# A change to a kernel

A Trainium2 kernel in raw Bass. Each change is traced through the code before it is run; then its result is given, and at the end why.

## The kernel

This version passes the check below. Parts that the changes do not touch are left out, as marked.

~~~python
from contextlib import ExitStack
import concourse.bass as bass
from concourse import mybir
F32 = mybir.dt.float32
BF16 = mybir.dt.bfloat16
U8 = mybir.dt.uint8
U32 = mybir.dt.uint32
ALU = mybir.AluOpType
ACT = mybir.ActivationFunctionType
AX = mybir.AxisListType
B = 16
T = 128
# ... lines 13 to 19 stand in the diff
H3, D3 = 8, 16
E0, F0 = 8, 64
F1 = 512
# ... lines 23 to 40 left out
def build_kernel(nc, a, out, scratch_q, scratch_k):
    ctx = ExitStack()
    with ctx:
        def sb(name, shape, dt=F32):
            return ctx.enter_context(nc.sbuf_tensor(name, shape, dt))
        def sem(name):
            return ctx.enter_context(nc.semaphore(name))
        bank = [ctx.enter_context(nc.psum_tensor(f"bank{i}", [P, 512], F32)) for i in range(8)]
        bank_bf = [b[:, :].bitcast(BF16) for b in bank]
# ... lines 50 to 57 left out
        ident = keep("ident", a["c_ident"], [P, P], group=loads_ln)
# ... lines 59 to 63 left out
        bias_cols = keep("bias_cols", a["bias_cols"], [P, 6], group=loads_products)
        iota8 = keep("iota8", a["c_iota8"], [P, E0])
        gs_w = keep("gs_w", a["gate_shared"], [P, E0 + 2 * F0])
# ... lines 67 to 72 left out
        b31 = keep("b31", a["L3_ffn_b1"].partition_broadcast(P), [P, F1])
# ... lines 74 to 76 left out
        x_sb = sb("x_sb", [P, B, D])
# ... lines 78 to 80 left out
        ident_bf = sb("ident_bf", [P, P], BF16)
        neg_ident = sb("neg_ident", [P, P], BF16)
        sel = sb("sel_bf", [P, H1 * T], BF16)
        ones = sb("ones", [P, P])
# ... lines 85 to 88 left out
        wgu1_q = sb("wgu1_q", [P, 2, F1], BF16)
        wd1_q = sb("wd1_q", [P, 4, D], BF16)
        w2_q = sb("w2_q", [P, D], BF16)
        w31_q = sb("w31_q", [P, F1], BF16)
        w32_q = sb("w32_q", [P, 4, D], BF16)
        w_stats = sb("w_stats", [P, 8])
        w_all = sb("w_all", [P, 8])
        w_scale = sb("w_scale", [P, 16])
        ctx_slot = sb("ctx_slot", [P, SLOTS, T])
        stats = sb("stats", [P, SLOTS, 16])
        xn = sb("xn", [P, SLOTS, D])
        xn_t = sb("xn_t", [P, SLOTS, T])
# ... lines 101 to 105 left out
        q_parts = sb("q_parts", [P, SLOTS, 3, T], BF16)
        resid = sb("resid", [P, SLOTS, 3, T])
# ... lines 108 to 112 left out
        probs = sb("probs", [P, 4, 512])
        rec = sb("rec", [P, SLOTS, H1])
        att = sb("att", [P, SLOTS, 512])
        att_t = sb("att_t", [P, SLOTS, 512])
# ... lines 117 to 120 left out
        yq = sb("yq", [P, SLOTS, D], BF16)
        yq_t = sb("yq_t", [P, SLOTS, T], BF16)
        hq = sb("hq", [P, SLOTS, F1], BF16)
        hq_t = att[:, :, 0:F1 // 2].bitcast(BF16)
        hid = sb("hid", [P, SLOTS, 576])
        gated = sb("gated", [P, SLOTS, 576])
        q0, k0 = hid, gated
        hs_t = sb("hs_t", [F0, SLOTS, T])
# ... lines 129 to 131 left out
        small = sb("small", [P, SLOTS, 12, 32])
        top = sb("top", [P, SLOTS, 8], U32)
        from_x = resid[:, :, :, :].rearrange("p s l k -> p s (l k)")[:, :, 0:E0 + 2 * F0]
# ... lines 135 to 144 stand in the diff
        maxima8 = small[:, :, :, :].rearrange("p s i n -> p (s i n)")[:, B * 16:B * 16 + B // GROUP]
        yq8 = probs[:, :, :].rearrange("p s w -> p (s w)").bitcast(BF16)[:, 0:B * D]
        yq8 = yq8.rearrange("p (g w) -> p g w", w=GROUP * D)
        yt8 = hq_t
        gs4 = sb("gs4", [P, 2, N4])
        y2 = v1[:, :, :, :].rearrange("p b h d -> p (b h d)")[:, 0:B * D].rearrange("p (b d) -> p b d", d=D)
        in_k = k_stack[:, :, :, :].rearrange("p s h k -> p (s h k)").bitcast(F32)
        in_q = q_stack[:, :, :, :].rearrange("p s h k -> p (s h k)").bitcast(F32)
# ... lines 153 to 159 left out
        wq_nat = hq[:, 0:3, :].rearrange("p g (c n) -> p g c n", n=P)
# ... lines 161 to 164 left out
        def wait(eng, s, value):
# ... lines 166 to 172 stand in the diff
                for j in range(SLOTS):
# ... lines 174 to 181 stand in the diff
        x_done = sem("x_done")
        n_loads, n_later, n_ln, n_products = len(loads), len(later), len(loads_ln), len(loads_products)
        def sems(prefix, names):
            return Semaphores(sem, prefix, names.split())
# ... lines 186 to 192 stand in the diff
        L0x = sems("l0x", "k_ps k v_ps v vv_ps vv kk_ps kk_h kk_r kk_parts")
        F = [sems(f"f{i}", "xn yT_ps yT g_ps u_ps s_ps sg h hh hT_ps hT hs o_ps "
# ... lines 195 to 213 left out
        def slot_count(layer, c):
            if layer == 0:
                return 16 * (c + 1)
# ... lines 217 to 224 stand in the diff
        @block.sync
        def _(sp):
# ... lines 227 to 249 left out
            for s in range(SLOTS):
                sp.wait_ge(k_saved[s], K_SAVES * 16 * B // SLOTS)
            for layer in range(1, 4):
# ... lines 253 to 259 stand in the diff
                    if not on(k, 0):
# ... lines 261 to 281 left out
            sp.wait_ge(loaded, 16 * (n_loads + 1))
        @block.tensor
        def _(pe):
# ... lines 285 to 301 stand in the diff
                    for u in range(2):
# ... lines 303 to 344 left out
            def values(sm, layer, U, n, s, u, b):
                pe.wait_ge(sm["p"], n + 1)
                if layer == 0:
                    wait(pe, sm["att"], n - 1)
                    for j in range(UNIT):
                        last = mm(bank[4 + u % 2][:, j * (D0 + 1):(j + 1) * (D0 + 1)],
                                  probs[:, (s * U + u) % 4, j * T:(j + 1) * T], v0[:, s, 2 * j + u, :],
                                  start=True, stop=True, skip_group_check=True)
# ... lines 353 to 358 stand in the diff
                if layer == 3:
# ... lines 360 to 369 left out
            def attention_step(layer):
# ... lines 371 to 373 left out
                def step(t, k, c):
                    sA, sM, sP, sD = (k % SLOTS), (k - 2) % SLOTS, (k - 3) % SLOTS, (k - 4) % SLOTS
# ... lines 376 to 384 stand in the diff
                                pe.wait_ge(sm["attT"], t - 3)
                            else:
                                wait(pe, L0x["v"], t)
                        tr(dst[:, 0:T], xn[:, sA, :], ident[:, :]).then_inc(ln["xnT_ps"], 1)
# ... lines 389 to 398 stand in the diff
                        scores(sm, layer, n, sM, u)
                    def shift_turn():
# ... lines 401 to 412 stand in the diff
                        values(sm, layer, U, (t - 3) * U + u, sP, u, t - 3)
                    def out_turn():
# ... lines 415 to 420 left out
                        else:
                            pe.wait_ge(sm["ot"], t - 3)
# ... lines 423 to 428 stand in the diff
                            last.then_inc(sm["oq_ps"], 1)
                    def att_turn():
                        pe.wait_ge(sm["att"], t - 3)
                        tr(bank[5][:, 0:P], att_t[:, sD, 0:P], ident[:, :]).then_inc(sm["attT_ps"], 1)
                    def out_project():
                        if layer == 1:
# ... lines 435 to 441 stand in the diff
# ... lines 442 to 527 left out
            def ffn1_step():
# ... lines 529 to 545 stand in the diff
                        wait(pe, f["h"], t - 2)
                        mm(gb[:, :], yq_t[:, s1, :], wgu1_q[:, 0, :], start=True, stop=True).then_inc(f["g_ps"], 1)
                        mm(ub[:, :], yq_t[:, s1, :], wgu1_q[:, 1, :], start=True, stop=True).then_inc(f["u_ps"], 1)
                    if on(k, 3):
# ... lines 550 to 556 stand in the diff
            def ffn0_step():
# ... lines 558 to 575 stand in the diff
                        mm(ub[:, :], y, wu0[:, :], start=True, stop=True).then_inc(f["u_ps"], 1)
                    if on(k, 3):
                        pe.wait_ge(f["hh"], t - 2)
# ... lines 579 to 599 stand in the diff
                def products(g):
# ... lines 601 to 607 stand in the diff
                    pe.wait_ge(f["xn"], g + 1)
                    wait(pe, f["yT"], g - 1)
                    for j in range(GROUP):
                        last = tr(bank_bf[g % 2][:, j * P:(j + 1) * P], yq8[:, g, j * D:(j + 1) * D], ident_bf[:, :])
# ... lines 612 to 664 stand in the diff
                d = {0: D0, 1: D1, 2: D1, 3: D3}[layer]
                def step(t, k, c):
# ... lines 667 to 698 left out
                    def xn_turned():
                        if on(k, 0):
                            wait(act, sm["q_ps"], t - 3)
# ... lines 702 to 708 stand in the diff
                        if layer == 0:
                            wait(act, sm["s"], (t - 3) * U)
                            act.wait_ge(sm["q_ps"], t + 1)
                            activation(q0[:, sA, 0:512], bank[7][:, :], ACT.Copy).then_inc(sm["q_h"], 1)
                            return
# ... lines 714 to 720 stand in the diff
                        activation(att[:, sD, 0:U * T], bank[4][:, 0:U * T], ACT.Copy).then_inc(sm["ot"], 1)
# ... lines 722 to 756 left out
            def ffn1_step():
# ... lines 758 to 770 stand in the diff
                                   ).then_inc(f["sg"], 1)
                return step
            def ffn0_step():
                f = F[0]
                def step(t, k, c):
# ... lines 776 to 809 stand in the diff
                        act.drain()
# ... lines 811 to 824 stand in the diff
            tt = nc.gpsimd.tensor_tensor
# ... lines 826 to 883 left out
            def ffn1_step():
                f = F[1]
                def step(t, k, c):
# ... lines 887 to 894 stand in the diff
                        pool.wait_ge(f["hf"], t)
                        tt(a_, a_, b_, ALU.add)
                        pool.drain()
                        tt(a_, a_, b_, ALU.subtract)
                        pool.drain()
                        tt(blocks(dst4[:, s1, cols], n), blocks(a_, n), per_block(sc, n), ALU.mult
                           ).then_inc(f["hh"], 1)
                        pool.drain()
                    if k < B + 2:
                        cols, _, n, (_, _, _, rs) = live4(k, s0)
                        pool.wait_ge(f["e"], t + 1)
                        tt(blocks(a4[:, cols], n), blocks(src4[:, k % 2, cols], n), per_block(rs, n), ALU.mult
                           ).then_inc(f["pw"], 1)
                return step
            def ffn0_step():
                f = F[0]
                def step(t, k, c):
                    s1, s2 = (k - 1) % SLOTS, (k - 2) % SLOTS
                    if on(k, 0):
                        rstd(1, t, k)
                    if on(k, 1):
                        pool.wait_ge(f["e"], 2 * t)
                        tt(small[:, s1, 2, 0:E0], euler[:, :], small[:, s1, 1, 0:E0], ALU.pow).then_inc(f["pw"], 1)
                    if on(k, 2):
                        pool.wait_ge(f["h"], 2 * (t - 1))
                        experts = hid[:, s2, 0:F1].rearrange("p (e f) -> p e f", e=E0)
                        tt(experts, experts,
                           small[:, s2, 8, 0:E0].rearrange("p (e o) -> p e o", o=1).to_broadcast([P, E0, F0]),
                           ALU.mult).then_inc(f["hh"], 1)
                return step
# ... lines 925 to 934 left out
            def ffn3_step():
                f = F[3]
                def step(t, k, c):
                    s0, s2 = k % SLOTS, (k - 2) % SLOTS
                    def col(s, i):
                        return stats[:, s, i:i + 1]
                    if on(k, 0):
                        rstd(7, t, k)
                        pool.drain()
                        tt(col(s0, 10), col(s0, 7), col(s0, 9), ALU.mult)
                        tt(y2[:, t, :], x_sb[:, t, :], bias_rows[:, B32, :], ALU.add)
                        pool.drain()
                        tt(col(s0, 10), col(s0, 10), col(s0, 9), ALU.mult)
                        pool.drain()
                        tt(col(s0, 10), col(s0, 10), rms_eps[:, :], ALU.add)
                        pool.drain()
                        tt(col(s0, 11), col(s0, 10), half_neg[:, :], ALU.pow).then_inc(f["fx"], 1)
                    if on(k, 2):
                        pool.wait_ge(f["sg"], t - 1)
                        tt(col(s2, 13), col(s2, 12), inv_f1[:, :], ALU.mult)
                        pool.drain()
                        tt(col(s2, 13), col(s2, 13), rms_eps[:, :], ALU.add)
                        pool.drain()
                        tt(col(s2, 14), col(s2, 13), half_neg[:, :], ALU.pow).then_inc(f["pw"], 1)
# ... lines 959 to 968 stand in the diff
            pipeline(pool, attention_step(2), 0, first=EARLY)
# ... lines 970 to 973 left out
        def _(dve):
# ... lines 975 to 1021 left out
                dve.sem_inc(prep["bf"], 1)
# ... lines 1023 to 1031 left out
                dve.sem_inc(prep["stats"], 1)
# ... lines 1033 to 1100 left out
            def residual(t4, psum, s, scale=None, half=0):
                x = x_sb[:, t4, :]
                if scale is None:
                    tt(x, psum, x, ALU.add).then_inc(x_done, 1)
                else:
                    stt(x, psum, scale, x, ALU.mult, ALU.add).then_inc(x_done, 1)
            def attention_step(layer):
# ... lines 1108 to 1110 left out
                def step(t, k, c):
# ... lines 1112 to 1119 left out
                    def xn_ready():
                        if on(k, 0):
# ... lines 1122 to 1124 left out
                            normalize(2 * layer, t, k, xn[:, sA, :]).then_inc(ln["xn"], 1)
                    def q_rest():
# ... lines 1127 to 1133 stand in the diff
                            drain()
# ... lines 1135 to 1235 left out
            def ffn1_step():
                f = F[1]
                gs, gs_up = gs4[:, 0, :], gs4[:, 1, :]
                def step(t, k, c):
# ... lines 1240 to 1248 left out
                    if 1 <= k < B + 3:
                        dve.wait_ge(f["pw"], t)
# ... lines 1251 to 1257 stand in the diff
                            ).then_inc(f["h"], 1)
                    if on(k, 0):
                        normalize(3, t, k, src[:, Y])
                    if k < B + 2:
                        drain()
                        cols, bs, n, tiles = live4(k, s0)
# ... lines 1264 to 1270 stand in the diff
                def step(t, k, c):
# ... lines 1272 to 1277 left out
                    if on(k, 0):
# ... lines 1279 to 1285 stand in the diff
                    if G1:
                        dve.wait_ge(f["s_ps"], t)
# ... lines 1288 to 1294 stand in the diff
                    drain()
# ... lines 1296 to 1300 left out
                    if G1:
# ... lines 1302 to 1308 stand in the diff
                        nc.vector.max(best, probs2)
# ... lines 1310 to 1317 left out
                        drain()
# ... lines 1319 to 1325 stand in the diff
                return step
            def seqs(g):
                return slice(g * GROUP, (g + 1) * GROUP)
            def flat(ap):
                return ap.rearrange("p b d -> p (b d)")
# ... lines 1331 to 1345 left out
            def ffn2_head(g, k, c):
                group_stats(g)
                if g:
                    group_normalized(g - 1)
            def ffn2(early):
                f = F[2]
                groups = B // GROUP
                def quantized(g):
                    quantize8(flat(y2[:, seqs(g), :]), yq8[:, g, :], w_scale[:, 12:13]).then_inc(f["xn"], 1)
# ... lines 1355 to 1365 stand in the diff
                dve.wait_ge(S2L["all"], 1)
# ... lines 1367 to 1374 left out
                for g in range(groups):
                    drain()
# ... lines 1377 to 1384 stand in the diff
                    s0, s1, s2, s3, s4 = [(k - i) % SLOTS for i in range(5)]
# ... lines 1386 to 1392 left out
                    if on(k, 0):
# ... lines 1394 to 1400 stand in the diff
                        reduce(small[:, s3, 2, 2:3], hid[:, s3, 0:F1], AX.X, ALU.max, apply_absolute_value=True)
# ... lines 1402 to 1419 left out
                    for src, rms, w_inv, cols, work, dst, name in rows:
# ... lines 1421 to 1427 stand in the diff
                        drain()
                        reduce(small[:, s0, 1, 2:3], xn[:, s0, :], AX.X, ALU.max, apply_absolute_value=True)
# ... lines 1430 to 1444 stand in the diff
    import concourse.bacc as bacc
# ... lines 1446 to 1480 left out
    t["c_ident"] = np.eye(P, dtype=np.float32)
# ... lines 1482 to 1488 stand in the diff
# ... lines 1489 to 1495 left out
~~~

## The check

Each version is built for the chip and then run in the instruction-level simulator with its race detector on. The run must end, and the outputs must be finite and agree with the reference within bounds. A version can fail by a data race, a semaphore race, a deadlock, NaN or inf, wrong values, a read of memory that it has not written, or a refusal by the build. The simulator fills memory that was never written with NaN and refuses most reads of bytes that still belong to an earlier tile.

## Change 1, to the kernel above

~~~diff
--- before.py
+++ after.py
@@ -13,7 +13,7 @@
 D = 128
 P = 128
 SLOTS = 4
-EARLY = 2
+EARLY = SLOTS
 LN_EPS = 1e-5
 H0, D0 = 8, 64
 H1, D1 = 16, 8
@@ -135,10 +135,9 @@
         W4, N4 = F1 + D, (F1 + D) // BLK
         HID, Y = slice(0, F1), slice(F1, W4)
         src4 = v0[:, :, :, :].rearrange("p s h d -> p (s h d)")[:, 0:2 * W4].rearrange("p (s w) -> p s w", s=2)
-        dst4 = probs[:, :, :].rearrange("p s w -> p (s w)").bitcast(BF16)[:, 0:SLOTS * W4]
-        dst4 = dst4.rearrange("p (s w) -> p s w", s=SLOTS)
-        work4 = att_t[:, :, :].rearrange("p s w -> p (s w)")
-        a4, b4 = work4[:, 0:W4], work4[:, W4:2 * W4]
+        dst4 = sb("dst4", [P, SLOTS, W4], BF16)
+        work4 = sb("work4", [P, 2, W4])
+        a4, b4 = work4[:, 0, :], work4[:, 1, :]
         small4 = small[:, :, :, :].rearrange("p s i n -> p s (i n)")
         GROUP = 4
         stats8 = small[:, :, :, :].rearrange("p s i n -> p (s i n)")[:, 0:B * 16].rearrange("p (b i) -> p b i", i=16)
@@ -166,7 +165,7 @@
             if isinstance(value, int) and value <= 0:
                 return
             eng.wait_ge(s, value)
-        def pipeline(eng, step, last, first=0, early=None, after=0):
+        def pipeline(eng, step, last, first=0, early=None):
             for t in range(first, SLOTS):
                 step(t, t, 0)
             with eng.Fori(0, B // SLOTS - 1) as i:
@@ -174,8 +173,8 @@
                     step(i * SLOTS + (SLOTS + j), SLOTS + j, i + 1)
             for t in range(B, B + last):
                 step(t, t, t // SLOTS)
-                if early and 0 <= t - B - after < EARLY:
-                    early(t - B - after, t - B - after, 0)
+                if early:
+                    early(t - B, t - B, 0)
         loaded, loaded_later = sem("loaded"), sem("loaded_later")
         loaded_ln, loaded_products = sem("loaded_ln"), sem("loaded_products")
         ln_var, ln_rstd = sem("ln_var"), sem("ln_rstd")
@@ -186,7 +185,8 @@
         slot_loaded = [sem(f"slot_loaded{i}") for i in range(SLOTS)]
         q_saved = [sem(f"q_saved{i}") for i in range(SLOTS)]
         k_saved = [sem(f"k_saved{i}") for i in range(SLOTS)]
-        prep = sems("prep", "ones bf stats all scales quant tr_ps tr zero")
+        prep = sems("prep", "ones bf stats all scales quant tr_ps tr")
+        zeroed = sem("zeroed")
         S = [sems(f"l{i}", "q_ps q_h q_r parts s mx sh shT_ps shT ex "
                            "st p v av ot oq_ps att attT_ps attT o_ps") for i in range(4)]
         ln = sems("ln", "xn xnT_ps xnT")
@@ -217,8 +217,11 @@
             return 16 * (B // SLOTS) + PER_SEQ * (B // SLOTS) * (layer - 1) + PER_SEQ * (c + 1)
         def q_saved_count(layer, c):
             return 16 * Q_SAVES * ((B // SLOTS) * (layer - 1) + c + 1)
-        def q_bank(k):
-            return bank[2] if k < EARLY else bank[6]
+        q_bank = bank[6]
+        up_down = [(bank[0], bank[1]), (bank[2], bank[3])]
+        turned, hidden_t, out_bank = bank[6], bank[4], bank[5]
+        def routing(k):
+            return bank[6] if k < SLOTS else bank[7]
         def turn_before(c, k, d):
             return c + (k - d) // SLOTS - k // SLOTS
         block = ctx.enter_context(nc.Block())
@@ -253,7 +256,10 @@
                 H, d = (H1, D1) if layer < 3 else (H3, D3)
                 sm = S[layer]
                 if layer == 1:
-                    sp.wait_ge(prep["zero"], 1)
+                    sp.wait_ge(prep["scales"], 1)
+                    for stack in (in_k, in_q):
+                        sp.dma_start(stack[6 * D1:P, :], a["c_zero"].partition_broadcast(P - 6 * D1)
+                                     ).then_inc(zeroed, 16)
                 if layer > 1:
                     sp.wait_ge(S[layer - 1]["st"], B * H1 // UNIT)
                 def stacks(t, k, c):
@@ -285,17 +291,15 @@
             mm, tr = nc.tensor.matmul, nc.tensor.transpose
             pe.wait_ge(loaded_ln, 16 * n_ln)
             pe.wait_ge(prep["ones"], 1)
-            def turn_weights():
+            def turn_weights(g):
                 pe.wait_ge(prep["bf"], 1)
                 pe.wait_ge(prep["quant"], 1)
-                pe.wait_ge(L0x["kk_r"], 3 * B)
-                for g in range(3):
-                    if g >= 1:
-                        pe.wait_ge(prep["tr"], g)
-                    for c in range(4):
-                        last = tr(bank_bf[6][:, c * P:(c + 1) * P], wq_nat[:, g, c, :], ident_bf[:, :])
-                    last.then_inc(prep["tr_ps"], 1)
-                pe.wait_ge(prep["tr"], 3)
+                pe.wait_ge(F[0]["e"], 2 * B)
+                if g >= 1:
+                    pe.wait_ge(prep["tr"], g)
+                for c in range(4):
+                    last = tr(bank_bf[7][:, c * P:(c + 1) * P], wq_nat[:, g, c, :], ident_bf[:, :])
+                last.then_inc(prep["tr_ps"], 1)
             def scores0(sm, n, s):
                 wait(pe, sm["ex"], 2 * n)
                 for j in range(UNIT):
@@ -353,6 +357,8 @@
                     last.then_inc(sm["av"], 1)
                     return
                 if u == 0:
+                    if isinstance(b, int) and b == 0 and layer < 3:
+                        pe.wait_ge(F[layer - 1]["hT"], B)
                     wait(pe, sm["ot"], b)
                     pe.wait_ge(sm["v"], b + 1)
                 cols = slice(u * T, (u + 1) * T)
@@ -376,9 +382,9 @@
                     def turn_xn():
                         pe.wait_ge(ln["xn"], layer * B + t + 1)
                         if layer:
-                            dst = q_bank(k)
+                            dst = q_bank
                             if k == 0 and layer < 3:
-                                pe.wait_ge(F[layer - 1]["h"], 2 * (B - 1) if layer == 1 else B - 1)
+                                pe.wait_ge(F[layer - 1]["yT"], B)
                         else:
                             dst = bank[7]
                             if on(k, 4):
@@ -389,10 +395,15 @@
                     def query():
                         pe.wait_ge(ln["xnT"], layer * B + t + 1)
                         wait(pe, sm["q_r"], t)
-                        mm(q_bank(k)[:, 0:T], wq, xn_t[:, sA, :], start=True, stop=True).then_inc(sm["q_ps"], 1)
+                        mm(q_bank[:, 0:T], wq, xn_t[:, sA, :], start=True, stop=True).then_inc(sm["q_ps"], 1)
                     def M(u):
                         n = (t - 2) * U + u
                         if u == 0 and layer:
+                            if k == 2 and layer == 1:
+                                pe.wait_ge(zeroed, 32)
+                                pe.wait_ge(F[0]["h"], 2 * (B - 1))
+                            if k == 2 and layer == 2:
+                                pe.wait_ge(F[1]["h"], B - 1)
                             pe.wait_ge(slot_loaded[sM], slot_count(layer, turn_before(c, k, 2)))
                             if layer == 2:
                                 pe.wait_ge(sm["v"], t - 1)
@@ -401,12 +412,18 @@
                         if layer < 3:
                             pe.wait_ge(sm["sh"], t - 1)
                             wait(pe, sm["shT"], t - 2)
+                            if k == 2 and layer == 1:
+                                pe.wait_ge(prep["tr"], 3)
                             tr(bank_bf[7][0:2 * H1, 0:P], shift[:, sM, 0:2 * H1], ident_bf[:, :]
                                ).then_inc(sm["shT_ps"], 1)
                     def ST(u):
                         if layer < 3 and u == 0:
+                            if k == 3:
+                                pe.wait_ge(F[layer - 1]["h"], 2 * B if layer == 1 else B)
                             pe.wait_ge(sm["shT"], t - 2)
                         if layer == 3 and u == 0:
+                            if k == 3:
+                                pe.wait_ge(x_done, 6 * B)
                             pe.wait_ge(slot_loaded[sP], slot_count(layer, turn_before(c, k, 3)))
                         scores_t(sm, layer, (t - 3) * U + u, sP, u)
                     def AV(u):
@@ -423,6 +440,8 @@
                             if layer == 2:
                                 wait(pe, x_done, 4 * B + t - 4)
                             else:
+                                if k == 4:
+                                    pe.wait_ge(x_done, 2 * B)
                                 wait(pe, sm["att"], t - 4)
                             for j in range(4):
                                 last = tr(bank[5][:, j * P:(j + 1) * P], att[:, sD, j * P:(j + 1) * P], ident[:, :])
@@ -435,7 +454,7 @@
                             return
                         if layer == 3:
                             pe.wait_ge(sm["ot"], t - 3)
-                            wait(pe, x_done, 6 * B + t - 4)
+                            pe.wait_ge(x_done, 6 * B + t - 4)
                             for u in range(U):
                                 last = mm(bank[5][:, 0:D], att[:, sD, u * P:(u + 1) * P], wo3[:, u, :],
                                           start=u == 0, stop=u == U - 1, skip_group_check=True)
@@ -529,17 +548,22 @@
                 f = F[1]
                 def step(t, k, c):
                     s1, s3 = (k - 1) % SLOTS, (k - 3) % SLOTS
-                    gb, ub = bank[2 + 2 * (s1 % 2)], bank[3 + 2 * (s1 % 2)]
+                    gb, ub = up_down[s1 % 2]
                     if k == 1:
+                        pe.wait_ge(S[1]["q_r"], B)
                         pe.wait_ge(S[1]["mx"], 4 * B)
+                    if k == 2:
                         pe.wait_ge(S[1]["p"], 4 * B)
+                    if k == 3:
+                        pe.wait_ge(S[1]["ot"], B)
+                        pe.wait_ge(S[1]["att"], B)
                     if on(k, 1) or on(k, 3):
                         pe.wait_ge(f["hh"], t)
                     if on(k, 1):
-                        tr(bank_bf[0][:, 0:P], dst4[:, s1, Y], ident_bf[:, :]).then_inc(f["yT_ps"], 1)
+                        tr(bank_bf[6][:, 0:P], dst4[:, s1, Y], ident_bf[:, :]).then_inc(f["yT_ps"], 1)
                     if on(k, 3):
                         for j in range(4):
-                            last = tr(bank_bf[6][:, j * P:(j + 1) * P], dst4[:, s1, j * P:(j + 1) * P], ident_bf[:, :])
+                            last = tr(bank_bf[4][:, j * P:(j + 1) * P], dst4[:, s1, j * P:(j + 1) * P], ident_bf[:, :])
                         last.then_inc(f["hT_ps"], 1)
                     if on(k, 1):
                         pe.wait_ge(f["yT"], t)
@@ -550,7 +574,7 @@
                         pe.wait_ge(f["hT"], t - 2)
                         wait(pe, x_done, 3 * B + t - 3)
                         for j in range(4):
-                            last = mm(bank[7][:, 128:256], hq_t[:, s3, j * P:(j + 1) * P], wd1_q[:, j, :],
+                            last = mm(out_bank[:, 128:256], hq_t[:, s3, j * P:(j + 1) * P], wd1_q[:, j, :],
                                       start=j == 0, stop=j == 3)
                         last.then_inc(f["o_ps"], 1)
                 return step
@@ -558,18 +582,22 @@
                 f = F[0]
                 def step(t, k, c):
                     s0, s1, s3 = k % SLOTS, (k - 1) % SLOTS, (k - 3) % SLOTS
-                    gb, ub = bank[2 + 2 * (s1 % 2)], bank[3 + 2 * (s1 % 2)]
+                    gb, ub = up_down[s1 % 2]
                     if k == 0:
                         pe.wait_ge(loaded_later, 16 * n_later)
+                        pe.wait_ge(L0x["kk_r"], 3 * B)
+                    if k == 1:
                         pe.wait_ge(S[0]["ex"], 2 * B)
-                    if k == 1:
+                    if k == 2:
                         pe.wait_ge(S[0]["p"], 2 * B)
+                    if k == 3:
+                        pe.wait_ge(S[0]["att"], 2 * B)
                     if on(k, 2):
                         wait(pe, f["e"], 2 * t - 3)
                     if on(k, 1):
                         pe.wait_ge(f["yT"], t)
                         y = xn_t[:, s1, :]
-                        mm(bank[1][:, 0:136], y, gs_w[:, :], start=True, stop=True).then_inc(f["s_ps"], 1)
+                        mm(routing(k)[:, 0:136], y, gs_w[:, :], start=True, stop=True).then_inc(f["s_ps"], 1)
                         wait(pe, f["sg"], t - 2)
                         mm(gb[:, :], y, wg0[:, :], start=True, stop=True).then_inc(f["g_ps"], 1)
                         wait(pe, f["h"], 2 * (t - 2))
@@ -579,21 +607,25 @@
                         wait(pe, x_done, B + t - 3)
                         wait(pe, f["hT"], t - 3)
                         for j in range(4):
-                            tr(bank[6][:, j * P:(j + 1) * P], hid[:, s3, j * P:(j + 1) * P], ident[:, :])
-                        tr(bank[7][0:F0, 256:256 + P], hid[:, s3, 512:576], ident[:, :]).then_inc(f["hT_ps"], 1)
+                            tr(hidden_t[:, j * P:(j + 1) * P], hid[:, s3, j * P:(j + 1) * P], ident[:, :])
+                        tr(out_bank[0:F0, 256:256 + P], hid[:, s3, 512:576], ident[:, :]).then_inc(f["hT_ps"], 1)
                     if on(k, 0):
                         pe.wait_ge(f["xn"], t + 1)
                         wait(pe, f["yT"], t)
-                        tr(bank[0][:, 0:P], xn[:, s0, :], ident[:, :]).then_inc(f["yT_ps"], 1)
+                        if 1 <= k <= SLOTS:
+                            pe.wait_ge(f["e"], 2 * min(k, SLOTS - 1) - 1)
+                        tr(turned[:, 0:P], xn[:, s0, :], ident[:, :]).then_inc(f["yT_ps"], 1)
                     if on(k, 3):
                         pe.wait_ge(f["hs"], t - 2)
                         pe.wait_ge(f["hT"], t - 2)
-                        o = bank[7][:, 128:256]
+                        o = out_bank[:, 128:256]
                         mm(o, hs_t[:, s3, :], sd0[:, :], start=True, stop=False, skip_group_check=True)
                         for j in range(4):
                             last = mm(o, att_t[:, s3, j * P:(j + 1) * P], wd0[:, j, :], start=False,
                                       stop=j == 3, skip_group_check=True)
                         last.then_inc(f["o_ps"], 1)
+                    if B <= k < B + 3:
+                        turn_weights(k - B)
                 return step
             def ffn2(early):
                 f = F[2]
@@ -601,7 +633,7 @@
                     pe.wait_ge(f["yT"], g + 1)
                     wait(pe, x_done, 5 * B + (g - 1) * GROUP)
                     for j in range(GROUP):
-                        last = mm(bank[6 + g % 2][:, j * D:(j + 1) * D], yt8[:, g, j * T:(j + 1) * T], w2_q[:, :],
+                        last = mm(bank[2 + g % 2][:, j * D:(j + 1) * D], yt8[:, g, j * T:(j + 1) * T], w2_q[:, :],
                                   start=True, stop=True)
                     last.then_inc(f["o_ps"], 1)
                 for g in range(B // GROUP):
@@ -612,53 +644,56 @@
                     last.then_inc(f["yT_ps"], 1)
                     if g:
                         products(g - 1)
-                    if 0 <= g - 2 < EARLY:
+                    if g >= 2:
                         early(g - 2, g - 2, 0)
                 products(B // GROUP - 1)
+                for t in range(B // GROUP - 2, EARLY):
+                    early(t, t, 0)
             def ffn3_step():
                 f = F[3]
                 def step(t, k, c):
                     s1, s3 = (k - 1) % SLOTS, (k - 3) % SLOTS
                     if k == 1:
-                        pe.wait_ge(S[3]["p"], 2 * B)
+                        pe.wait_ge(S[3]["q_r"], B)
+                    if k == 3:
+                        pe.wait_ge(S[3]["ot"], B)
+                        pe.wait_ge(x_done, 7 * B)
                     if on(k, 1):
                         pe.wait_ge(f["xn"], t)
-                        tr(bank_bf[0][:, 0:P], yq[:, s1, :], ident_bf[:, :]).then_inc(f["yT_ps"], 1)
+                        tr(bank_bf[6][:, 0:P], yq[:, s1, :], ident_bf[:, :]).then_inc(f["yT_ps"], 1)
                     if on(k, 3):
                         pe.wait_ge(f["hh"], t - 2)
                         for j in range(4):
-                            last = tr(bank_bf[6][:, j * P:(j + 1) * P], hq[:, s3, j * P:(j + 1) * P], ident_bf[:, :])
+                            last = tr(bank_bf[4][:, j * P:(j + 1) * P], hq[:, s3, j * P:(j + 1) * P], ident_bf[:, :])
                         last.then_inc(f["hT_ps"], 1)
                     if on(k, 1):
                         pe.wait_ge(f["yT"], t)
                         wait(pe, f["h"], t - 2)
-                        mm(bank[2 + s1 % 2][:, :], yq_t[:, s1, :], w31_q[:, :], start=True, stop=True
+                        mm(bank[s1 % 2][:, :], yq_t[:, s1, :], w31_q[:, :], start=True, stop=True
                            ).then_inc(f["g_ps"], 1)
                     if on(k, 3):
                         pe.wait_ge(f["hT"], t - 2)
                         wait(pe, x_done, 7 * B + t - 3)
                         for j in range(4):
-                            last = mm(bank[7][:, 128:256], hq_t[:, s3, j * P:(j + 1) * P], w32_q[:, j, :],
+                            last = mm(out_bank[:, 128:256], hq_t[:, s3, j * P:(j + 1) * P], w32_q[:, j, :],
                                       start=j == 0, stop=j == 3)
                         last.then_inc(f["o_ps"], 1)
                 return step
-            pipeline(pe, attention_step(0), 4, early=ffn0_step(), after=2)
-            turn_weights()
+            pipeline(pe, attention_step(0), 4, early=ffn0_step())
             pipeline(pe, ffn0_step(), 4, first=EARLY, early=attention_step(1))
-            pipeline(pe, attention_step(1), 4, first=EARLY, early=ffn1_step(), after=2)
+            pipeline(pe, attention_step(1), 4, first=EARLY, early=ffn1_step())
             pipeline(pe, ffn1_step(), 4, first=EARLY, early=attention_step(2))
             pipeline(pe, attention_step(2), 4, first=EARLY)
             ffn2(attention_step(3))
-            pipeline(pe, attention_step(3), 4, first=EARLY, early=ffn3_step(), after=2)
+            pipeline(pe, attention_step(3), 4, first=EARLY, early=ffn3_step())
             pipeline(pe, ffn3_step(), 4, first=EARLY)
         @block.scalar
         def _(act):
             activation = nc.scalar.activation
-            def turned_weights():
-                for g in range(3):
-                    act.wait_ge(prep["tr_ps"], g + 1)
-                    dst = wd1_q[:, :, :].rearrange("p c n -> p (c n)") if g == 2 else wgu1_q[:, g, :]
-                    activation(dst, bank_bf[6][:, 0:F1], ACT.Copy).then_inc(prep["tr"], 1)
+            def turned_weights(g):
+                act.wait_ge(prep["tr_ps"], g + 1)
+                dst = wd1_q[:, :, :].rearrange("p c n -> p (c n)") if g == 2 else wgu1_q[:, g, :]
+                activation(dst, bank_bf[7][:, 0:F1], ACT.Copy).then_inc(prep["tr"], 1)
             def attention_step(layer):
                 sm = S[layer]
                 U = (H0 if layer in (0, 3) else H1) // UNIT
@@ -702,7 +737,7 @@
                             act.wait_ge(ln["xnT_ps"], layer * B + t + 1)
                             if layer == 1 and k == 0:
                                 act.wait_ge(F[0]["u_ps"], B)
-                            activation(xn_t[:, sA, :], (q_bank(k) if layer else bank[7])[:, 0:T], ACT.Copy).then_inc(ln["xnT"], 1)
+                            activation(xn_t[:, sA, :], (q_bank if layer else bank[7])[:, 0:T], ACT.Copy).then_inc(ln["xnT"], 1)
                     def query():
                         if not on(k, 0):
                             return
@@ -714,7 +749,7 @@
                         if layer > 1 or not isinstance(c, int) or c > 0:
                             act.wait_ge(q_saved[sA], q_saved_count(layer, c) - 16 * Q_SAVES)
                         act.wait_ge(sm["q_ps"], t + 1)
-                        activation(q_parts[:, sA, 0, :], q_bank(k)[:, 0:T], ACT.Identity,
+                        activation(q_parts[:, sA, 0, :], q_bank[:, 0:T], ACT.Identity,
                                    bias=bias_cols[:, layer - 1:layer]).then_inc(sm["q_h"], 1)
                     if layer and on(k, 4):
                         act.wait_ge(sm["av"], (t - 3) * U)
@@ -758,13 +793,13 @@
                 f = F[1]
                 def step(t, k, c):
                     s1, s3 = (k - 1) % SLOTS, (k - 3) % SLOTS
-                    gb = bank[2 + 2 * (s1 % 2)]
+                    gb = up_down[s1 % 2][0]
                     if on(k, 1):
                         act.wait_ge(f["yT_ps"], t)
-                        activation(yq_t[:, s1, :], bank_bf[0][:, 0:P], ACT.Copy).then_inc(f["yT"], 1)
+                        activation(yq_t[:, s1, :], bank_bf[6][:, 0:P], ACT.Copy).then_inc(f["yT"], 1)
                     if on(k, 3):
                         act.wait_ge(f["hT_ps"], t - 2)
-                        activation(hq_t[:, s3, :], bank_bf[6][:, 0:F1], ACT.Copy).then_inc(f["hT"], 1)
+                        activation(hq_t[:, s3, :], bank_bf[4][:, 0:F1], ACT.Copy).then_inc(f["hT"], 1)
                     if on(k, 1):
                         act.wait_ge(f["g_ps"], t)
                         activation(gated[:, s1, 0:F1], gb[:, :], ACT.Silu, scale=w_scale[:, 5:6]
@@ -776,34 +811,38 @@
                     s0, s1, s3 = k % SLOTS, (k - 1) % SLOTS, (k - 3) % SLOTS
                     if on(k, 3):
                         act.wait_ge(f["hT_ps"], t - 2)
-                        activation(att_t[:, s3, :], bank[6][:, :], ACT.Copy).then_inc(f["hT"], 1)
+                        activation(att_t[:, s3, :], hidden_t[:, :], ACT.Copy).then_inc(f["hT"], 1)
                     if on(k, 1):
                         act.wait_ge(f["g_ps"], t)
-                        activation(gated[:, s1, 0:F1], bank[2 + 2 * (s1 % 2)][:, :], ACT.Silu)
+                        activation(gated[:, s1, 0:F1], up_down[s1 % 2][0][:, :], ACT.Silu)
                         act.wait_ge(f["e"], 2 * t - 1)
                         activation(gated[:, s1, F1:F1 + F0], from_x[:, s1, 8:8 + F0], ACT.Silu).then_inc(f["sg"], 1)
                     if on(k, 0):
                         act.wait_ge(f["yT_ps"], t + 1)
                         wait(act, f["u_ps"], t - 3)
-                        activation(xn_t[:, s0, :], bank[0][:, 0:P], ACT.Copy).then_inc(f["yT"], 1)
+                        activation(xn_t[:, s0, :], turned[:, 0:P], ACT.Copy).then_inc(f["yT"], 1)
+                    if B <= k < B + 3:
+                        turned_weights(k - B)
                 return step
             def ffn2(early):
                 f = F[2]
                 for g in range(B // GROUP):
                     act.wait_ge(f["yT_ps"], g + 1)
                     activation(yt8[:, g, :], bank_bf[g % 2][:, 0:GROUP * T], ACT.Copy).then_inc(f["yT"], 1)
-                    if 0 <= g - 2 < EARLY:
+                    if g >= 2:
                         early(g - 2, g - 2, 0)
+                for t in range(B // GROUP - 2, EARLY):
+                    early(t, t, 0)
             def ffn3_step():
                 f = F[3]
                 def step(t, k, c):
                     s1, s2, s3 = (k - 1) % SLOTS, (k - 2) % SLOTS, (k - 3) % SLOTS
                     if on(k, 1):
                         act.wait_ge(f["yT_ps"], t)
-                        activation(yq_t[:, s1, :], bank_bf[0][:, 0:P], ACT.Copy).then_inc(f["yT"], 1)
+                        activation(yq_t[:, s1, :], bank_bf[6][:, 0:P], ACT.Copy).then_inc(f["yT"], 1)
                     if on(k, 3):
                         act.wait_ge(f["hT_ps"], t - 2)
-                        activation(hq_t[:, s3, :], bank_bf[6][:, 0:F1], ACT.Copy).then_inc(f["hT"], 1)
+                        activation(hq_t[:, s3, :], bank_bf[4][:, 0:F1], ACT.Copy).then_inc(f["hT"], 1)
                     if on(k, 2):
                         act.wait_ge(f["h"], t - 1)
                         activation(hid[:, s2, 0:F1], gated[:, s2, 0:F1], ACT.Gelu)
@@ -811,14 +850,13 @@
                         activation(gated[:, s2, 0:F1], hid[:, s2, 0:F1], ACT.Square,
                                    accum_out=stats[:, s2, 12:13]).then_inc(f["sg"], 1)
                 return step
-            pipeline(act, attention_step(0), 4, early=ffn0_step(), after=2)
-            turned_weights()
+            pipeline(act, attention_step(0), 4, early=ffn0_step())
             pipeline(act, ffn0_step(), 4, first=EARLY, early=attention_step(1))
-            pipeline(act, attention_step(1), 4, first=EARLY, early=ffn1_step(), after=2)
+            pipeline(act, attention_step(1), 4, first=EARLY, early=ffn1_step())
             pipeline(act, ffn1_step(), 4, first=EARLY, early=attention_step(2))
             pipeline(act, attention_step(2), 4, first=EARLY)
             ffn2(attention_step(3))
-            pipeline(act, attention_step(3), 4, first=EARLY, early=ffn3_step(), after=2)
+            pipeline(act, attention_step(3), 4, first=EARLY, early=ffn3_step())
             pipeline(act, ffn3_step(), 4, first=EARLY)
         @block.gpsimd
         def _(pool):
@@ -887,8 +925,6 @@
                     s0, s1 = k % SLOTS, (k - 1) % SLOTS
                     if on(k, 0):
                         rstd(3, t, k)
-                    if k == 1:
-                        pool.wait_ge(S[1]["av"], 4 * B)
                     if 1 <= k < B + 3:
                         cols, _, n, (_, sc, _, _) = live4(k - 1, s1)
                         a_, b_ = a4[:, cols], b4[:, cols]
@@ -959,10 +995,6 @@
                 return step
             pipeline(pool, attention_step(0), 1)
             pool.wait_ge(L0x["vv"], 3 * B)
-            pool.wait_ge(prep["scales"], 1)
-            nc.gpsimd.memset(in_q, 0.0)
-            nc.gpsimd.memset(in_k, 0.0).then_inc(prep["zero"], 1)
-            pool.drain()
             pipeline(pool, ffn0_step(), 4, early=attention_step(1))
             pipeline(pool, attention_step(1), 0, first=EARLY)
             pipeline(pool, ffn1_step(), 4, early=attention_step(2))
@@ -1127,7 +1159,7 @@
                         if on(k, 0) and layer:
                             wait(dve, sm["parts"], t - 3)
                             dve.wait_ge(sm["q_h"], t + 1)
-                            stt(resid[:, sA, 0, :], q_bank(k)[:, 0:T], bias_cols[:, layer - 1:layer],
+                            stt(resid[:, sA, 0, :], q_bank[:, 0:T], bias_cols[:, layer - 1:layer],
                                 q_parts[:, sA, 0, :], ALU.add, ALU.subtract).then_inc(sm["q_r"], 1)
                     def shifts():
                         if on(k, 2) and layer == 0:
@@ -1251,7 +1283,7 @@
                         cols = live4(k - 1, s1)[0]
                         binades(a4[:, cols], b4[:, cols]).then_inc(f["hf"], 1)
                     if on(k, 2):
-                        ub = bank[3 + 2 * (s2 % 2)]
+                        ub = up_down[s2 % 2][1]
                         dve.wait_ge(f["sg"], t - 1)
                         dve.wait_ge(f["u_ps"], t - 1)
                         stt(src[:, HID], ub[:, :], w_scale[:, 6:7], gated[:, s2, 0:F1], ALU.mult, ALU.mult
@@ -1264,7 +1296,7 @@
                         block_scales(src[:, cols], n, tiles, gs[:, bs], gs_up[:, bs]).then_inc(f["e"], 1)
                     if on(k, 4):
                         held(dve, "dve", f["o_ps"], t - 3)
-                        residual(t - 4, bank[7][:, 128:256], s4, w_scale[:, 7:8])
+                        residual(t - 4, out_bank[:, 128:256], s4, w_scale[:, 7:8])
                 return step
             def ffn0_step():
                 f = F[0]
@@ -1279,7 +1311,7 @@
                         ln_stats(1, t, k)
                     if on(k, 4):
                         held(dve, "dve", f["o_ps"], t - 3)
-                        residual(t - 4, bank[7][:, 128:256], s4)
+                        residual(t - 4, out_bank[:, 128:256], s4)
                     if on(k, 0):
                         wait(dve, f["yT_ps"], t - 3)
                         normalize(1, t, k, xn[:, s0, :]).then_inc(f["xn"], 1)
@@ -1288,7 +1320,7 @@
                     if k == 1:
                         dve.wait_ge(L0x["kk_parts"], B)
                     if G1:
-                        copy(from_x[:, s1, :], bank[1][:, 0:136]).then_inc(f["e"], 1)
+                        copy(from_x[:, s1, :], routing(k)[:, 0:136]).then_inc(f["e"], 1)
                     if G2:
                         dve.wait_ge(f["pw"], t - 1)
                         reduce(total[:, 0:1], e2, AX.X, ALU.add)
@@ -1302,7 +1334,7 @@
                         ts(less1, logits, low1, None, ALU.subtract).then_inc(f["e"], 1)
                     if on(k, 3):
                         dve.wait_ge(f["hT_ps"], t - 2)
-                        copy(hs_t[:, s3, :], bank[7][0:F0, 256:256 + P]).then_inc(f["hs"], 1)
+                        copy(hs_t[:, s3, :], out_bank[0:F0, 256:256 + P]).then_inc(f["hs"], 1)
                     if G2:
                         ts(probs2, e2, total[:, 1:2], None, ALU.mult)
                         drain()
@@ -1319,7 +1351,7 @@
                         tt(weight, both, probs2, ALU.mult)
                         dve.wait_ge(f["sg"], t - 1)
                         dve.wait_ge(f["u_ps"], t - 1)
-                        tt(hid[:, s2, 0:F1], gated[:, s2, 0:F1], bank[3 + 2 * (s2 % 2)][:, :], ALU.mult
+                        tt(hid[:, s2, 0:F1], gated[:, s2, 0:F1], up_down[s2 % 2][1][:, :], ALU.mult
                            ).then_inc(f["h"], 1)
                         tt(hid[:, s2, F1:F1 + F0], gated[:, s2, F1:F1 + F0], from_x[:, s2, 72:136], ALU.mult
                            ).then_inc(f["h"], 1)
@@ -1355,11 +1387,9 @@
                 def residuals(g):
                     x = x_sb[:, seqs(g), :]
                     dve.wait_ge(f["o_ps"], g + 1)
-                    stt(flat(x), bank[6 + g % 2][:, :], w_scale[:, 11:12], flat(x), ALU.mult, ALU.add)
+                    stt(flat(x), bank[2 + g % 2][:, :], w_scale[:, 11:12], flat(x), ALU.mult, ALU.add)
                     drain()
                     tt(x, x, bias_rows[:, BF2:BF2 + 1, :].to_broadcast([P, GROUP, D]), ALU.add).then_inc(x_done, GROUP)
-                for g in range(EARLY, groups):
-                    ffn2_head(g, g, 0)
                 group_normalized(groups - 1)
                 drain()
                 reduce(w_scale[:, 11:12], maxima8, AX.X, ALU.max).then_inc(S2L["amax"], 1)
@@ -1377,8 +1407,10 @@
                     if g + 1 < groups:
                         quantized(g + 1)
                     residuals(g)
-                    if 0 <= g - 1 < EARLY:
+                    if g >= 1:
                         early(g - 1, g - 1, 0)
+                for t in range(groups - 1, EARLY):
+                    early(t, t, 0)
             def ffn3_step():
                 f = F[3]
                 def step(t, k, c):
@@ -1394,7 +1426,7 @@
                         ln_stats(7, t, k)
                     if on(k, 4):
                         held(dve, "dve", f["o_ps"], t - 3)
-                        stt(x_sb[:, t - 4, :], bank[7][:, 128:256], small[:, s4, 2, 0:1], y2[:, t - 4, :],
+                        stt(x_sb[:, t - 4, :], out_bank[:, 128:256], small[:, s4, 2, 0:1], y2[:, t - 4, :],
                             ALU.mult, ALU.add).then_inc(x_done, 1)
                     if on(k, 3):
                         dve.wait_ge(f["sg"], t - 2)
@@ -1421,7 +1453,7 @@
                         ts(dst, work, RNE23, 127.0, ALU.subtract, ALU.min).then_inc(f[name], 1)
                     if on(k, 2):
                         dve.wait_ge(f["g_ps"], t - 1)
-                        stt(gated[:, s2, 0:F1], bank[2 + s2 % 2][:, :], small[:, s2, 1, 0:1], b31[:, :],
+                        stt(gated[:, s2, 0:F1], bank[s2 % 2][:, :], small[:, s2, 1, 0:1], b31[:, :],
                             ALU.mult, ALU.add).then_inc(f["h"], 1)
                     if on(k, 0):
                         normalize(7, t, k, xn[:, s0, :])
@@ -1430,15 +1462,15 @@
                 return step
             dve.wait_ge(prep["ones"], 1)
             dve.wait_ge(loaded_ln, 16 * n_ln)
-            pipeline(dve, attention_step(0), 4, early=ffn0_step(), after=2)
+            pipeline(dve, attention_step(0), 4, early=ffn0_step())
             drain()
             dve.sem_inc(prep["quant"], 1)
             pipeline(dve, ffn0_step(), 4, first=EARLY, early=attention_step(1))
-            pipeline(dve, attention_step(1), 4, first=EARLY, early=ffn1_step(), after=2)
+            pipeline(dve, attention_step(1), 4, first=EARLY, early=ffn1_step())
             pipeline(dve, ffn1_step(), 4, first=EARLY, early=attention_step(2))
-            pipeline(dve, attention_step(2), 4, first=EARLY, early=ffn2_head, after=1)
+            pipeline(dve, attention_step(2), 4, first=EARLY, early=ffn2_head)
             ffn2(attention_step(3))
-            pipeline(dve, attention_step(3), 4, first=EARLY, early=ffn3_step(), after=2)
+            pipeline(dve, attention_step(3), 4, first=EARLY, early=ffn3_step())
             pipeline(dve, ffn3_step(), 4, first=EARLY)
 def kernel(**inputs):
     import numpy as np
@@ -1482,7 +1514,8 @@
     t["c_iota8"] = np.tile(np.arange(E0, dtype=np.float32), (P, 1))
     pick = lambda h: np.tile(np.repeat(np.eye(h, dtype=np.float32), T, 1), (2, 1))
     t["c_sel"] = pick(H1)
-    nc = bacc.Bacc("TRN2", target_bir_lowering=False, num_devices=1)
+    t["c_zero"] = np.zeros((SLOTS * H1 * T // 2,), np.float32)
+    nc = bacc.Bacc("TRN2", target_bir_lowering=False, num_devices=1, dynamic_dma_scratch_size=2048)
     arrays, aps = {}, {}
     for n, v in t.items():
         v = np.ascontiguousarray(v)
~~~

### Trace

1. Hunks in order.
 - `EARLY` 2→4. `dst4` and `work4` become own tensors. `after` is dropped from `pipeline`.
 - `prep["zero"]` becomes `zeroed`. `q_bank` is fixed to bank 6; `up_down`, `turned`, `hidden_t`, `out_bank` and `routing` are new.
 - SP zero-fills rows 48..127 of `in_k` and `in_q`; the Pool memsets go.
 - `turn_weights(g)` moves to bank 7, one in each of the first three ffn0 tail steps. Attention gets new waits at k = 0, 2, 3, 4.
 - ffn0/1/3 banks move to 0..6. ffn2 products go to banks 2/3.
 - ffn2 runs four early attention(3) steps. Pool loses its `av` wait. `c_zero` is added and the DMA scratch set to 2048.

2. Space. `dst4` is 4·640·2 = 5120 bytes and `work4` is 2·640·4 = 5120 bytes, 10240 more per partition. The default carveout is 16 KiB by the Trainium skill's SBUF page; setting 2048 would give back 14336. The full total cannot be formed, but the net moves downward.

3. Pipeline arithmetic. Every `early` pipeline has `last` = 4, so `early(0..3)` follow tail steps B..B+3, and the next pipeline has `first=4`, so its prologue is empty. Each step is issued exactly once. On DVE, `ffn2_head` takes g = 0..3, matching the removed loop over `range(EARLY, groups)`. Head 3 runs after step B+3, where sequence 15 gets its residual.

4. Zero-fill shape. `c_zero` has 4·16·128/2 = 4096 floats; the stack is 4·16·128 bf16 viewed as 4096 F32. Rows 48..127 are 80 = `P - 6 * D1`. Both DMAs add 16, and PE waits `zeroed` 32, the full sum, before the first M of layer 1. In layers 1 and 2 the slot loads use rows 0..47, disjoint from the fill. Who read the staging before? The fill waits `prep["scales"]`, as the memset did, but the memset also followed Pool's attention(0) and `vv`. SP first waits all `k_saved`. The staging readers are left out, so some doubt stays.

5. Bank 6 in ffn0, k=0: PE waits `kk_r` 3B. Is this reachable after PE step B? The kk lines are left out; Pool runs attention(0) with `last` 1, which suggests lag one and therefore completion by step B. Nothing printed contradicts it.

6. Routing bank 6, k=1..3. At k=1 the matmul writes bank 6 after `yT` 1. The transpose later in the step waits `e` ≥ 1, the first `from_x` copy. DVE adds two to `e` per step, so the copy of step k is number 2k-1: 1, 3, 5. At k=4 the wait is 5 and routing has moved to bank 7. Middle step t=8: before bank 7 is rewritten `e` ≥ 13 holds, the copy of step 7. Both reuses are ordered.

7. `up_down` in ffn0. k=1 uses banks 0/1 after `ex` 2B; k=2 uses 2/3 after `p` 2B; k=3 uses banks 4/5 after `att` 2B and `x_done` B. Could `ex` 2B come only from an ACT step after early(1)? Sequence 15 has its M stage at B+1. The ACT exp placement for layer 0 is left out; if it lay at B+2, ACT would block in early(1) on `g_ps`. This is the main hang suspicion, neither shown nor excluded.

8. Turning weights. At k=B, PE waits `e` 2B. DVE's last `e` is in its step B and needs `s_ps`, already issued, plus Pool. `quant` comes after DVE's attention(0) pipeline, long before. At B+1 PE waits `tr` 1, which ACT gives at the end of its step B. `tr` 3 arrives in ACT step B+2, before attention(1) early(2) needs bank 7. No cycle.

9. Attention(1) against ffn0. `q_bank` waits `yT` B. M at k=2 waits `h` 30: sequences 0..14 are consumed, and the last even one, 14, used banks 0/1. ST at k=3 waits `h` 32, freeing 2/3. AV waits `hT` B for bank 4. `x_done` 2B at k=4 frees bank 5. All are produced by ffn0 steps, B+3 at the latest, that precede the matching attention(1) steps. Layer 2 repeats this with `h` 15 and 16, one per sequence.

10. ffn1 against attention(1). `mx` is a DVE stage at lag 2, so 4B is complete at B+1; k=2 waits `p`; k=3 waits `ot` B and `att` B, produced at B+3. Bank 5 is held by `x_done` 3B. Pool's removed `av` wait guarded `probs`, where `dst4` no longer lives; `a4` and `b4` have left `att_t`.

11. ffn2. PE order: products(0), products(1), early(0), products(2), early(1), products(3), early(2), early(3). Products(2) reuses bank 2 after `x_done` 5B+4, residuals(0). DVE: residuals(1), early(0), quantized(3), residuals(2), early(1), residuals(3), early(2), early(3). Quantized(3) needs early(0) finished, whose `q_h` ACT supplies after `yT` 3. No loop. Products(3) waits `yT` 4, so banks 0/1 are read before early(2). ST waits `x_done` 6B for 2/3.

12. `y2` over `v1`. Head 1 writes columns 0..511, head 2 512..1023, head 3 1024..1535. With a per-sequence `v1` of 16·9 = 144 columns (shape inferred), sequence 12 starts at 1728. The `v1` columns of sequences 13..15 lie above every early write. `stats8` occupies slot 0 of `small`, which attention(2) does not use.

13. ffn3. Banks 0/1 now hold g with only `q_r` awaited at k=1. Do layer-3 scores use them? ST for layer 3 waits `slot_loaded` itself and the shift stage is `layer < 3`, which points to no M scores there. Bank 4 has `ot` B; bank 5 has `x_done` 7B.

14. SBUF slots in overlap. `from_x` slot 3 is last read at ffn0 step B+1 and `resid` slot 3 written in early(3). `gated` slot 0 at ffn0 k=1 replaces sequence 12's `k0`, last used by PE before the `g_ps` increment, and matmuls complete in program order. `yq8` in `probs` is read by all transposes before `st` of layer 3.

15. Weighing: each moved bank has a matching wait, and the counts agree with their producers. The riskiest new access is bank 6 at ffn0 k=0 during attention(0)'s tail, closed by `pe.wait_ge(L0x["kk_r"], 3 * B)`. Remaining danger is a hang from left-out stage placement in layer 0, then a race with the staging that the zero DMAs overwrite. A pass is forecast.

Verdict before the run: it passes the check (chance of passing: 70 in 100).

### Result

The version passed the check. It also gave the right result on a Trainium2 chip.

## Why change 1 passed

A near version deadlocked:

~~~text
DeadlockException: Deadlock detected!
simulate(): machine quiescent with 16 timeline(s) still parked — deadlock:
  Core 0: PE waits for PL, PL waits for PE.
  The program has branches, so an instruction said to be still to come may never run.
  Core 0: PE is stuck at I-2400 (Matmult, kernel.py:563): f1_hh (Sem186) is 0 and must be >= 1. PL I-5880 (TensorTensor, kernel.py:938) would add 1, but comes 5 instructions after I-5875, where PL is stuck; 9 more instructions would add to it.
  Core 0: PL is stuck at I-5875 (EventSemaphore, just before kernel.py:934): l1_av
~~~

From that version to this one:

~~~diff
--- before.py
+++ after.py
@@ -384,6 +384,6 @@
                         if layer:
                             dst = q_bank
-                            if k == 0:
-                                pe.wait_ge(F[layer - 1]["yT"], B if layer < 3 else B // GROUP)
+                            if k == 0 and layer < 3:
+                                pe.wait_ge(F[layer - 1]["yT"], B)
                         else:
                             dst = bank[7]
@@ -926,6 +926,4 @@
                     if on(k, 0):
                         rstd(3, t, k)
-                    if k == 1:
-                        pool.wait_ge(S[1]["av"], 4 * B)
                     if 1 <= k < B + 3:
                         cols, _, n, (_, sc, _, _) = live4(k - 1, s1)
~~~

The easiest place to break is Pool's ffn1 step at `k == 1`. With `after` gone, `early(t - B, t - B, 0)` issues PE's ffn1 early(1) right after attention(1) step B+1. That step waits `pe.wait_ge(f["hh"], t)`, value 1. Sequence 15 reaches `values` only at step B+2.

The near version kept `pool.wait_ge(S[1]["av"], 4 * B)`, value 64, ahead of the `hh` increment. So PE waited for Pool, and Pool waited for products that stand later in PE's own stream. The message shows this: PE at `f1_hh` 0, needing 1, and PL parked at `l1_av`. This version deletes the wait. The bytes it protected are safe without it, because `dst4` is now its own tensor instead of a view of `probs`. In the old kernel `after=2` put early(1) after step B+3, so the wait could be met.

The other differing line would likely hang too (not run alone). For layer 3, PE's early(0) at g=2 would wait for `yT` 4, whose g=3 transposes PE has not issued. `k == 0 and layer < 3` drops that wait. ffn2 uses banks 0 to 3, so bank 6 needs none from it. The rule, that an in-order stream cannot wait for its own later work, comes from code and message.

The trace in hindsight. The forecast was right. Step 10 decided the memory side: the removed `av` wait protected `probs`, which the ffn1 scratch has left. It never asked whether keeping the wait would block, which is what the near run shows. Step 11 traced the ffn2 order correctly but did not name the absent layer-3 `yT` wait.

Step 1 is false in "ffn0/1/3 banks move to 0..6": `routing(k)` gives bank 7 from k=4.

The counts in steps 6, 9 and 11 (`e` 13, `h` 30 and 32, `x_done` 5B+4) recount correctly. Steps 4, 5, 7, 12 and 13 rested on left-out lines or inferred shapes. The result settles step 7's doubt about a hang over `ex`, and the simulator found no race in the zero-filled staging.

To carry over. When the next stage's first steps are moved earlier into a pipeline's tail, check each wait in them against the increments already issued in the stream it depends on. If a wait is dropped for this, check that the buffers it protected are no longer shared.
